# A change to a kernel

A Trainium2 kernel in Tile. Each change is traced through the code before it is run; then its result is given, and at the end why.

## The inputs

The reference program's inputs, by name, type and shape:

~~~text
x: float32 [16, 100, 256]
ctx_1024: float32 [16, 361, 256]
mask_Bx1x1xS2_ff1: float32 [16, 1, 1, 361]
L0_xattn_wq: float32 [256, 256]
L0_xattn_bq: float32 [256]
L0_xattn_wk: float32 [256, 256]
L0_xattn_bk: float32 [256]
L0_xattn_wv: float32 [256, 256]
L0_xattn_bv: float32 [256]
L0_xattn_wo: float32 [256, 256]
L0_xattn_bo: float32 [256]
L0_ffn_norm_g: float32 [256]
L0_ffn_norm_b: float32 [256]
L0_ffn_slot_g: float32 [256]
L0_ffn_slot_b: float32 [256]
L0_ffn_scale: float32 [1]
L0_ffn_slot_embeds: float32 [16, 64, 256]
L0_ffn_Wg: float32 [16, 256, 512]
L0_ffn_bg: float32 [16, 512]
L0_ffn_Wu: float32 [16, 256, 512]
L0_ffn_bu: float32 [16, 512]
L0_ffn_Wd: float32 [16, 512, 256]
L0_ffn_bd: float32 [16, 256]
~~~

## The kernel

This version passes the check below. Parts that the changes do not touch are left out, as marked.

~~~python
from collections import deque
from contextlib import ExitStack
import concourse.bass as bass
import concourse.tile as tile
from concourse import mybir
from concourse._compat import with_exitstack
from concourse.masks import make_identity
F32 = mybir.dt.float32
AF = mybir.ActivationFunctionType
ALU = mybir.AluOpType
AX = mybir.AxisListType
PSUM = bass.MemoryType.PSUM
DRAM = bass.MemoryType.DRAM
B, N, D = 16, 100, 256
H, HD = 16, 16
S2 = 361
KC = 120
E, S, F = 16, 64, 512
ES = E * S
P = 128
KD = D // P
FC = F // P
GROUPS = (2, 2, 4, 4, 4)
QE = 4
NQ = E // QE
EPS = 1e-5
NEVER = float("inf")
SLACK = 0.6
MASK_DMA = 5.0
COLD = 7.0
HOP = 0.12
class Clock:
    def __init__(self, banks):
        self.t = {"PE": 0.0, "DVE": 0.0, "ACT": 0.0, "POOL": 0.0}
        self.table = None
        self.banks = deque([0.0] * banks)
    def run(self, engine, dur, *after):
        start = max(self.t[engine], *after, 0.0)
        if engine == "PE" and start < COLD:
            dur *= 2.0
        self.t[engine] = start + dur
        return start + dur + HOP
    def pe(self, cols, *after):
        return self.run("PE", cols * 0.00167, *after)
    def psum_dve(self, cols, *after):
        return self.run("DVE", 0.13 + cols * 0.0011, *after)
    def copy(self, cols, *after):
        return self.run("ACT", 0.14 + cols * 0.00088, *after)
    def act(self, table, cols, *after):
        dur = 0.15 + cols * 0.00096
        if table != self.table:
            self.table = table
            dur += 1.28
        return self.run("ACT", dur, *after)
    def bank(self):
        return self.banks.popleft()
    def free(self, t):
        self.banks.append(t)
    def bank_ready(self, n):
        return max(list(self.banks)[:n], default=0.0)
class Task:
    def __init__(self, gen, clock, at_once=1):
        self.gen, self.clock, self.done = gen, clock, False
        self.kind, self.at_once = gen.__name__, at_once
        self.step()
    def step(self):
        try:
            self.when, self.banks, *rest = next(self.gen)
            self.needs = rest[0] if rest else (0.5, 0.5, 0.5)
        except StopIteration:
            self.done = True
    def ready(self):
        t = self.when() if callable(self.when) else self.when
        return max(t, self.clock.bank_ready(self.banks))
@with_exitstack
def xattn_ffn_kernel(
# ... lines 77 to 81 left out
    wq: bass.AP,
    bq: bass.AP,
    wk: bass.AP,
    bk: bass.AP,
    wv: bass.AP,
    bv: bass.AP,
    wo: bass.AP,
    bo: bass.AP,
# ... lines 90 to 102 left out
):
    nc = tc.nc
    ctx.enter_context(tc.manual_schedule())
    ck = Clock(4)
    const = ctx.enter_context(tc.tile_pool(name="const", bufs=1))
    dram = ctx.enter_context(tc.tile_pool(name="dram", bufs=1, space=DRAM))
    two = ctx.enter_context(tc.tile_pool(name="two", bufs=2))
    ps_at = ctx.enter_context(tc.tile_pool(name="ps_at", bufs=1, space=PSUM))
    at_all = ps_at.tile([P, 4, 512], F32, name="at")
    ps_mm = ctx.enter_context(tc.tile_pool(name="ps_mm", bufs=4, space=PSUM))
    def mm_tile(name):
        return ps_mm.tile([P, 512], F32, tag="mm", name=name)
    starts = [sum(GROUPS[:g]) for g in range(len(GROUPS))]
    NG = max(GROUPS)
    accs, x_t = {}, {}
    def load_x(g):
        accs[g] = two.tile([N, NG, D], F32, tag="acc", name="acc", bufs=3)
        step = 2 if g else 1
        for i in range(0, GROUPS[g], step):
            b = starts[g] + i
            nc.sync.dma_start(
                accs[g][:, i : i + step, :], x[b : b + step].rearrange("b n d -> n b d")
            )
            if b == 0:
                load_kv(0)
        x_t[g] = ck.t["PE"] + 7.0 if g else 3.9
    loads, kv_t = {}, {}
    def load_kv(b):
        c_sb = two.tile([P, 3, D], F32, tag="c_sb", name="c_sb")
        nc.sync.dma_start(c_sb[:KC, 0:2, :], kv[b, : 2 * KC].rearrange("(c p) d -> p c d", p=KC))
        nc.sync.dma_start(c_sb[: S2 - 2 * KC, 2, :], kv[b, 2 * KC :])
        loads[b] = c_sb
        kv_t[b] = ck.t["PE"] + 6.0 if b else 5.4
    w_sb = {}
    def load_w(name, w, queue=nc.scalar):
        w_sb[name] = const.tile([P, KD, D], F32, name=name)
        queue.dma_start(w_sb[name], w.rearrange("(k p) o -> p k o", p=P))
    ident = const.tile([P, P], F32, name="ident")
    make_identity(nc, ident)
    neghalf = const.tile([P, 8], F32, name="neghalf")
    nc.gpsimd.memset(neghalf, -0.5)
    RING = 5 * QE * NG * P
    ring = const.tile([P, RING], F32, name="ring")
    se = ring[:, : ES // P * D].rearrange("p (c d) -> p c d", d=D)
    mrow = ring[:B, ES // P * D : ES // P * D + S2]
    mrow_d = dram.tile([B, S2], F32, name="mrow_d")
    NPAR = 8 + E * FC
    at = ES // P * D + S2 + 3
    par1 = ring[:NPAR, at : at + P]
    par2 = ring[: E * FC, at + P : at + 2 * P]
    pattern = ring[:, at + 2 * P : at + 3 * P]
    assert at + 3 * P <= QE * NQ * GROUPS[0] * P
    mask0 = two.tile([P, 4, 3 * N], F32, tag="aT", name="mask0")
    mask0 = mask0.rearrange("p r n -> p (r n)")[:, :S2]
    nc.vector.memset(mask0, 0.0)
    MAXROW, MASKROW = (16, 0), (17, 1)
    load_x(0)
    nc.scalar.dma_start(mrow, mask.rearrange("b i j k -> (b i j) k"))
    nc.scalar.dma_start(
        mask0.rearrange("(r c) s -> r c s", c=32)[:, MASKROW[0], :],
        mask[0].rearrange("i j k -> (i j) k").to_broadcast([4, S2]),
    )
    load_w("wk", wk)
    para = const.tile([4, P], F32, name="para")
    for i, v in enumerate((bq, bk)):
        nc.scalar.dma_start(para[2 * i : 2 * i + 2, :], v.rearrange("(a p) -> a p", p=P))
    nc.scalar.activation(two.tile([P, 8], F32, tag="rstd", name="warm"), neghalf, AF.Exp)
    load_w("wq", wq, nc.sync)
    load_w("wv", wv, nc.sync)
    bcs = {}
    def load_bc(name, v):
        bcs[name] = const.tile([P, D], F32, name=name + "_bc")
        nc.gpsimd.dma_start(bcs[name], v.partition_broadcast(P))
    load_bc("bv", bv)
    sc_bc = const.tile([P, 1], F32, name="sc_bc")
    def late_parameters():
        for i, v in enumerate((slot_g, slot_b, norm_g, norm_b)):
            nc.gpsimd.dma_start(par1[2 * i : 2 * i + 2, :], v.rearrange("(a p) -> a p", p=P))
        nc.gpsimd.dma_start(par1[8:NPAR, :], bg.rearrange("e (a p) -> (e a) p", p=P))
        nc.gpsimd.dma_start(par2, bu.rearrange("e (a p) -> (e a) p", p=P))
        nc.gpsimd.dma_start(sc_bc, scale.partition_broadcast(P))
    idv = ident.rearrange("p (j c) -> p j c", c=32)
    sel = const.tile([P, 2], F32, name="sel")
    e_max = const.tile([P, 2], F32, name="e_max")
    e_mask = const.tile([P, 2], F32, name="e_mask")
    for par in range(2):
        nc.vector.tensor_reduce(
            sel[:, par : par + 1], idv[:, :, 16 * par : 16 * par + 16], AX.XY, ALU.add
        )
        for t, row in ((e_max, MAXROW[par]), (e_mask, MASKROW[par])):
            nc.vector.tensor_reduce(t[:, par : par + 1], idv[:, :, row : row + 1], AX.XY, ALU.add)
    hm = const.tile([P, 2], F32, name="hm")
    nc.vector.tensor_scalar_mul(hm, sel, HD**-0.5)
    mxps = []
    for par in range(2):
        mp = const.tile([N, P], F32, name=f"mxp{par}")
        nc.vector.memset(mp, 0.0)
        mxps.append(mp)
    def value_pads(vp, engine=nc.vector):
        vp = vp.rearrange("p (c x k w) -> p c x k w", c=3, k=4, w=HD)
        for c in range(3):
            engine.memset(vp[:, c, :, 1:3, :], 0.0)
            engine.memset(vp[:, c, :, 1:3, 0:1], 1.0)
        return vp
    vpads = []
    def pads_work():
        for i in range(2):
            vpads.append(
                value_pads(const.tile([P, 3 * H * 32], F32, name=f"vpad{i}"), nc.gpsimd)
            )
            ck.run("POOL", 2.6)
            if i == 0:
                late_parameters()
                ck.run("POOL", 3.6)
    early_kT, early_vpads = [], []
    def early_work():
        at = QE * NQ * GROUPS[0] * P
        for i in range(2):
            yield 17.0, 0, (0.0, 0.0, 0.0)
            early_vpads.append(value_pads(ring[:, at : at + 3 * H * 32], nc.gpsimd))
            ck.run("POOL", 3.0)
            at += 3 * H * 32
            n = KD * 2 * S2
            early_kT.append(ring[:, at : at + n].rearrange("p (k t s) -> p k t s", k=KD, t=2))
            at += n
        assert at <= RING
    wo_sb = const.tile([P, KD, D], F32, name="wo_sb")
    bo_bc = const.tile([P, D], F32, name="bo_bc")
    ones = const.tile([P, P], F32, name="ones")
    nc.vector.memset(ones, 1.0)
    def late_loads():
        nc.vector.tensor_scalar(mrow, mrow, -1.0, 1e9, ALU.add, ALU.mult)
        ck.run("DVE", 0.35)
        nc.sync.dma_start(mrow_d, mrow)
        load_kv(1)
        nc.sync.dma_start(wo_sb, wo.rearrange("(k p) o -> p k o", p=P))
        nc.sync.dma_start(bo_bc, bo.partition_broadcast(P))
    parT = const.tile([P, NPAR + E * FC], F32, name="parT")
    ba = const.tile([P, 4], F32, name="ba")
    sgb = const.tile([P, 4], F32, name="sgb")
    bq_c = [ba[:, i : i + 1] for i in (0, 1)]
    bk_c = [ba[:, i : i + 1] for i in (2, 3)]
    sg_c = [sgb[:, i : i + 1] for i in (0, 1)]
    sb_c = [sgb[:, i : i + 1] for i in (2, 3)]
    ng_c = [parT[:, i : i + 1] for i in (4, 5)]
    nb_c = [parT[:, i : i + 1] for i in (6, 7)]
    def col(base, e, fc):
        i = base + e * FC + fc
        return parT[:, i : i + 1]
    qb = const.tile([P, KD, 2], F32, name="qb")
    kb = const.tile([P, KD, 2], F32, name="kb")
    kb2 = const.tile([P, 1], F32, name="kb2")
    par_t = [NEVER]
    z_done = set()
    def bias_work():
        yield (lambda: 6.0 if z_done else NEVER), 1
        pt = mm_tile("ba_t")
        nc.tensor.transpose(pt[:, :4], para, ident[:4, :4])
        nc.vector.tensor_copy(ba, pt[:, :4])
        t = ck.run("DVE", 0.2, ck.run("PE", 0.2, 4.4, ck.bank()))
        ck.free(t)
        for t, b_c, m, e in ((kb, bk_c, sel, e_max), (qb, bq_c, hm, e_mask)):
            for oc in range(KD):
                for par in range(2):
                    nc.vector.scalar_tensor_tensor(
                        out=t[:, oc, par : par + 1],
                        in0=b_c[oc],
                        scalar=m[:, par : par + 1],
                        in1=e[:, par : par + 1],
                        op0=ALU.mult,
                        op1=ALU.add,
                    )
                    par_t[0] = ck.run("DVE", 0.13)
            if t is kb:
                nc.vector.scalar_tensor_tensor(
                    out=kb2,
                    in0=e_mask[:, 0:1],
                    scalar=-1e9,
                    in1=kb[:, 0, 0:1],
                    op0=ALU.mult,
                    op1=ALU.add,
                )
                nc.vector.tensor_scalar(mask0, mask0, 1e9, kb2, ALU.mult, ALU.add)
                ck.run("DVE", 0.5)
    bo_t = [NEVER]
    def parameter_work():
        yield 14.0, 0, (0.0, 0.0, 0.0)
        nc.gpsimd.dma_start(
            se, slot_embeds.rearrange("e s d -> (e s) d").rearrange("(c p) d -> p c d", p=P)
        )
        yield 22.0, 1, (0.4, 0.15, 0.3)
        pt = mm_tile("par_t")
        nc.tensor.transpose(pt[:, :NPAR], par1, ident[:NPAR, :NPAR])
        nc.tensor.transpose(pt[:, NPAR : NPAR + E * FC], par2, ident[: E * FC, : E * FC])
        nc.scalar.copy(parT, pt[:, : NPAR + E * FC])
        t = ck.copy(132, ck.run("PE", 0.4, 22.0, ck.bank()))
        ck.free(t)
        nc.vector.tensor_scalar_mul(sgb, parT[:, :4], sc_bc)
        ck.run("DVE", 0.15, t)
    def bo_work():
        yield 14.0, 0, (0.0, 0.4, 0.0)
        nc.vector.tensor_reduce(pattern[:, 0:1], idv[:, :, 0:32:HD], AX.XY, ALU.add)
        nc.vector.tensor_copy(pattern[:, 1:], pattern[:, 0:1].to_broadcast([P, P - 1]))
        ck.run("DVE", 0.35)
        yield (lambda: 16.0 if 1 in values_t else NEVER), 1, (1.0, 0.45, 0.0)
        ps = mm_tile("bo_ps")
        for oc in range(KD):
            nc.tensor.matmul(
                ps[:, :D], lhsT=pattern, rhs=wo_sb[:, oc, :], start=oc == 0, stop=oc == KD - 1
            )
        nc.vector.tensor_tensor(bo_bc, bo_bc, ps[:, :D], ALU.subtract)
        t = ck.psum_dve(256, ck.pe(512, ck.bank()))
        ck.free(t)
        bo_t[0] = t
    seT = const.tile([P, KD, ES], F32, name="seT")
    def stats(src, n, mv):
        st = two.tile([P, 6], F32, tag="st", name="st")
        nc.vector.bn_stats(st[:n], src)
        nc.vector.bn_aggr(mv, st[:n])
        return 0.6
    def rstd(var, n, w, twice=False):
        r = two.tile([P, 8], F32, tag="rstd", name="rstd")
        if twice:
            nc.vector.tensor_scalar(r[:n, :w], var, 1.0 + EPS, EPS * EPS, ALU.mult, ALU.add)
        else:
            nc.vector.tensor_scalar_add(r[:n, :w], var, EPS)
        nc.gpsimd.tensor_tensor(r[:n, :w], r[:n, :w], neghalf[:n, :w], ALU.pow)
        return r
    def slot_work():
        mv = const.tile([P, ES // P, 2], F32, name="mv")
        t = 0.0
        for c in range(ES // P):
            yield 24.0, 0, (0.0, 0.6, 0.0)
            t = ck.run("DVE", stats(se[:, c, :], P, mv[:, c, :]))
        r = rstd(mv[:, :, 1], P, ES // P)
        nc.vector.scalar_tensor_tensor(
            out=mv[:, :, 0], in0=mv[:, :, 0], scalar=-1.0, in1=r, op0=ALU.mult, op1=ALU.mult
        )
        t = ck.run("DVE", 0.2, ck.run("POOL", 0.7, ck.run("DVE", 0.15)))
        ts = []
        for c in range(ES // P):
            yield t, 0, (0.0, 0.0, 0.5)
            nc.scalar.activation(
# ... lines 346 to 348 left out
        for g in range(2):
            for kd in range(KD):
                yield ts[4 * g + 3], 1, (0.5, 0.0, 0.7)
                ps = mm_tile("se_t")
                for c in range(4):
                    nc.tensor.transpose(
                        ps[:, c * P : (c + 1) * P],
                        se[:, g * 4 + c, kd * P : (kd + 1) * P],
                        ident,
                    )
                dst = seT[:, kd, g * 512 : (g + 1) * 512]
                nc.scalar.activation(dst, ps, AF.Identity, bias=sb_c[kd], scale=sg_c[kd])
                t = ck.copy(512, ck.run("PE", 0.45, ck.bank(), ts[4 * g + 3]))
                ck.free(t)
            seT_t[g] = t
    seT_t = [NEVER, NEVER]
    with_bo = {}
    qps, keys, values_t, values_of, cxs_of, out_t = {}, {}, {}, {}, {}, {}
    def query_work(b, n=2):
# ... lines 368 to 370 left out
        mv4 = two.tile([N, 2, 2], F32, tag="mv4", name="mv4")
        for i in range(n):
            ck.run("DVE", stats(accs[g][:, i0 + i, :], N, mv4[:, i, :]), x_t[g])
        r4 = rstd(mv4[:, :n, 1], N, n)
        t = ck.run("POOL", 0.7, ck.run("DVE", 0.15))
        yield t, 0, (0.0, 0.45 * n, 0.0)
        z4 = const.tile([N, 2, D], F32, tag="z4", name="z4")
        for i in range(n):
            nc.vector.tensor_scalar(
# ... lines 380 to 383 left out
                ALU.subtract,
                ALU.mult,
            )
            t = ck.run("DVE", 0.35, t)
        z_done.add(b)
        yield t, 1, (0.2 * n, 0.0, 0.25 * n)
        xT = const.tile([P, KD, 2 * N], F32, tag="xT", name="xT")
        ps = mm_tile("x_t")
        for kd in range(KD):
            for i in range(n):
                nc.tensor.transpose(
                    ps[:, (n * kd + i) * N : (n * kd + i + 1) * N],
                    z4[:, i, kd * P : (kd + 1) * P],
                    ident[:N, :N],
                )
        nc.scalar.copy(
            xT[:, :, : n * N], ps[:, : KD * n * N].rearrange("p (k n) -> p k n", k=KD)
        )
        t = ck.copy(200 * n, ck.run("PE", 0.2 * n, t, ck.bank()))
        ck.free(t)
        yield t, 1, (0.7 * n, 0.5 * n, 0.5 * n)
        if b % 2 == 0:
            qp = two.tile([P, KD, 2, 2 * N], F32, tag="qp", name="qp")
# ... lines 407 to 409 left out
        ps = mm_tile("q_ps")
        for oc in range(KD):
            for kd in range(KD):
                nc.tensor.matmul(
                    ps[:, oc * n * N : (oc + 1) * n * N],
                    lhsT=w_sb["wq"][:, kd, oc * P : (oc + 1) * P],
# ... lines 416 to 418 left out
                )
        t = max(ck.pe(400 * n, t, ck.bank()), par_t[0] if par_t[0] < NEVER else 10.5)
        for oc in range(KD):
            src = ps[:, oc * n * N : (oc + 1) * n * N]
            nc.vector.tensor_scalar(
                qp[:, oc, 0, cols], src, hm[:, 0:1], qb[:, oc, 0:1], ALU.mult, ALU.add
            )
            nc.scalar.activation(
                qp[:, oc, 1, cols], src, AF.Identity, bias=qb[:, oc, 1:2], scale=hm[:, 1:2]
            )
            first = ck.psum_dve(100 * n, t)
            t = ck.copy(100 * n, first)
            if b == oc == 0:
                qps[b] = (qp, first)
        ck.free(t)
        for i in range(n):
            qps.setdefault(b + i, (qp, t))
        yield (lambda: bo_t[0]), 0, (0.0, 0.0, 0.0)
        a = accs[g][:, i0 : i0 + n, :]
        nc.gpsimd.tensor_tensor(a, a, bo_bc[:N].unsqueeze(1).to_broadcast([N, n, D]), ALU.add)
        t = ck.run("POOL", 0.55 * n)
        for i in range(n):
            with_bo[b + i] = t
    def key_work(b):
        yield (lambda: 0.0 if b in loads else NEVER), 0, (0.0, 0.0, 0.0)
        if b + 1 < B and b + 1 not in loads:
            load_kv(b + 1)
        c_sb = loads[b]
        cT = const.tile([P, KD, S2], F32, tag="cT", name="cT")
        ts = []
        for kd in range(KD):
            yield kv_t[b], 1, (0.4, 0.0, 0.5)
            ps = mm_tile("c_t")
            for c in range(3):
                n = KC if c < 2 else S2 - 2 * KC
                nc.tensor.transpose(
                    ps[:, c * KC : c * KC + n],
                    c_sb[:n, c, kd * P : (kd + 1) * P],
                    ident[:n, :n],
                )
            nc.scalar.copy(cT[:, kd, :], ps[:, :S2])
            ts.append(ck.copy(361, ck.run("PE", 0.33, ck.bank(), kv_t[b])))
            ck.free(ts[-1])
        t = max(ts)
        early = group_of[b] == 1
        kT = early_kT[b % 2] if early else None
        for oc in range(KD):
            yield (
                lambda: t if kT is not None or keys_fit(b) else NEVER
            ), 1, (1.3, 0.65, 0.65)
            if kT is None:
                live.add(b)
                kT = two.tile([P, KD, 2, S2], F32, tag="kT", name="kT")
            ps = mm_tile("k_ps")
            for kd in range(KD):
                nc.tensor.matmul(
                    ps[:, :S2],
                    lhsT=w_sb["wk"][:, kd, oc * P : (oc + 1) * P],
# ... lines 477 to 479 left out
                )
            tk = max(ck.pe(722, t, ck.bank()), par_t[0] if par_t[0] < NEVER else 10.2)
            for par in range(2):
                one = slice(par, par + 1)
                if b == oc == par == 0:
                    nc.vector.scalar_tensor_tensor(
# ... lines 486 to 488 left out
                        in1=mask0,
                        op0=ALU.mult,
                        op1=ALU.add,
                    )
                    tk = ck.psum_dve(361, tk)
                elif par == 0 if group_of[b] < 2 else oc == 0:
                    nc.vector.tensor_scalar(
                        kT[:, oc, par, :], ps[:, :S2], sel[:, one], kb[:, oc, one], ALU.mult, ALU.add
                    )
                    tk = ck.psum_dve(361, tk)
                else:
                    nc.scalar.activation(
# ... lines 501 to 505 left out
                    )
                    tk = ck.copy(361, tk)
            ck.free(tk)
            for par in range(2):
                first = b == oc == par == 0
                keys[b, 2 * oc + par] = (kT, tk if first else tk + MASK_DMA)
                if first:
                    continue
                nc.sync.dma_start(
                    kT.rearrange("(r c) k t s -> r c k t s", c=32)[:, MASKROW[par], oc, par, :],
                    mrow_d[b : b + 1].to_broadcast([4, S2]),
                )
        vp = values_of[b] = (early_vpads if early else vpads)[b % 2]
        for c in range(3):
            yield (lambda: t if b or 0 in qps else NEVER), 1, (0.9, 0.45, 0.0)
            ps = mm_tile("v_ps")
            for kd in range(KD):
                nc.tensor.matmul(
                    ps[: KC + 1, :D],
                    lhsT=cT[:, kd, c * KC : c * KC + KC + 1],
                    rhs=w_sb["wv"][:, kd, :],
                    start=kd == 0,
                    stop=kd == KD - 1,
                )
            nc.vector.tensor_tensor(
                vp[: KC + 1, c, :, 0:4:3, :],
                ps[: KC + 1, :D].rearrange("p (x k w) -> p x k w", k=2, w=HD),
                bcs["bv"][: KC + 1, :].rearrange("p (x k w) -> p x k w", k=2, w=HD),
                ALU.add,
            )
            tv = ck.psum_dve(256, ck.pe(512, t, ck.bank()))
            ck.free(tv)
        values_t[b] = tv
    def later_keys(b):
        yield from key_work(b)
    def later_queries(b):
        yield from query_work(b)
    xns, xnTs = {}, {}
    def out_work(b):
        g = group_of[b]
        comb = None
        for cb in range(4):
            yield (lambda: cx_t.get((b, cb), NEVER)), 0, (0.0, 1.1, 0.0)
            cxs = cxs_of[b]
            oc, par = divmod(cb, 2)
            mine, comb = cxs[:, par, oc], cxs[:, 0]
            rs = const.tile([P, N], F32, tag="rs", name="rs", bufs=2)
            nc.vector.stream_shuffle(rs, mine, [MAXROW[par]] * 32)
            nc.vector.reciprocal(rs, rs)
            t = ck.run("DVE", 1.05, cx_t[b, cb])
            soon = b == GROUPS[0] - 1 and cb == 3
            (nc.vector if soon else nc.gpsimd).tensor_tensor(mine, mine, rs, ALU.mult)
            t = ck.run("DVE", 0.25) if soon else ck.run("POOL", 0.45, t)
            if par:
                yield t, 0, (0.0, 0.25, 0.0)
                nc.vector.tensor_tensor(comb[:, oc], comb[:, oc], mine, ALU.add)
                t = ck.run("DVE", 0.25, t)
        yield (lambda: max(t, with_bo.get(b, NEVER))), 1, (0.9, 0.45, 0.0)
        ps = mm_tile("o_ps")
        for oc in range(KD):
            nc.tensor.matmul(
                ps[:N, :D],
                lhsT=comb[:, oc, :],
                rhs=wo_sb[:, oc, :],
                start=oc == 0,
                stop=oc == KD - 1,
            )
        x1 = accs[g][:, b - starts[g], :]
        nc.vector.tensor_tensor(x1, ps[:N, :D], x1, ALU.add)
        t = ck.psum_dve(256, ck.pe(512, t, ck.bank()))
        ck.free(t)
        live_cxs.remove(b)
        yield t, 0, (0.0, 0.8, 0.0)
        z = xns[g][:, b - starts[g], :]
        mv1 = two.tile([N, 2], F32, tag="mv1", name="mv1")
        t = ck.run("DVE", stats(x1, N, mv1), t)
        r1 = rstd(mv1[:, 1:2], N, 1, twice=True)
        t = ck.run("POOL", 0.65, ck.run("DVE", 0.15, t))
        yield (lambda: t if not g or not left[g - 1] else NEVER), 0, (0.0, 0.4, 0.0)
        nc.vector.tensor_scalar(z, x1, mv1[:, 0:1], r1[:N, 0:1], ALU.subtract, ALU.mult)
        t = ck.run("DVE", 0.35, t)
        yield t, 1, (0.3, 0.0, 0.35)
        ps = mm_tile("xn_t")
        for kd in range(KD):
            nc.tensor.transpose(
                ps[:, kd * N : (kd + 1) * N], z[:, kd * P : (kd + 1) * P], ident[:N, :N]
            )
        i = b - starts[g]
        t = ck.run("PE", 0.2, t, ck.bank())
        for kd in range(KD):
            nc.scalar.activation(
# ... lines 597 to 601 left out
            )
            t = ck.copy(100, t)
        ck.free(t)
        out_t[b] = t
    class Unit:
        def __init__(self, b, cb):
            self.b, self.cb = b, cb
            self.oc, self.par = divmod(cb, 2)
            self.at = at_all
            qp, self.q_t = qps[b]
            self.q = qp[:, self.oc, self.par, b % 2 * N : (b % 2 + 1) * N]
            kT, self.k_t = keys[b, cb]
            self.k = kT[:, self.oc, self.par, :]
        def maxima(self):
            for r in range(4):
                rows = slice(32 * r, 32 * r + 32)
                nc.tensor.matmul(
                    self.at[:N, r, :S2], lhsT=self.q[rows], rhs=self.k[rows], start=True, stop=True
                )
            m = MAXROW[self.par]
            mxv = mxps[self.par].rearrange("p (j c) -> p j c", c=32)
            nc.vector.tensor_reduce(
                mxv[:, :, m : m + 1], self.at[:N, :, :S2], AX.X, ALU.max, negate=True
            )
            self.t = ck.run("DVE", 1.66, ck.run("PE", 0.87, self.q_t, self.k_t, free_t[0]))
            phase[0] = "max"
        def queries(self):
            tp = self.at[:, 0, 512 - N :]
            nc.tensor.transpose(tp, mxps[self.par], ident[:N, :N])
            self.q2 = two.tile([P, N], F32, tag="q2", name="q2")
            nc.vector.tensor_tensor(self.q2, tp, self.q, ALU.add)
            self.t = ck.run("DVE", 0.26, ck.run("PE", 0.15, self.t))
            phase[0] = "queries"
        def exponentials(self):
            for c in range(3):
                for r in range(4):
                    rows = slice(32 * r, 32 * r + 32)
                    nc.tensor.matmul(
                        self.at[: KC + 1, r, c * N : (c + 1) * N],
                        lhsT=self.k[rows, c * KC : c * KC + KC + 1],
                        rhs=self.q2[rows],
                        start=True,
                        stop=True,
                    )
            self.aT = two.tile([P, 4, 3 * N], F32, tag="aT", name="aT")
            nc.scalar.activation(self.aT[: KC + 1], self.at[: KC + 1, :, : 3 * N], AF.Exp)
            self.t = free_t[0] = ck.act("exp", 1080, ck.run("PE", 0.85, self.t))
            phase[0] = "exp"
            if self.cb == 3:
                live.discard(self.b)
        def values(self):
            if self.cb == 0:
                live_cxs.add(self.b)
                cxs_of[self.b] = two.tile([P, 2, KD, N], F32, tag="cxs", name="cxs")
                fill.append(Task(out_work(self.b), ck, 2))
            cx = mm_tile("cx")
            for c in range(3):
                n = KC if c < 2 else S2 - 2 * KC
                for r in range(4):
                    nc.tensor.matmul(
                        cx[32 * r : 32 * r + 32, :N],
                        lhsT=values_of[self.b][
# ... lines 664 to 678 left out
    live, live_cxs = set(), set()
    def keys_fit(b):
        return len(live) < 2
    def values_ready(u):
        if u.b not in values_t or (u.cb == 0 and len(live_cxs) == 2):
            return NEVER
        return max(u.t, values_t[u.b])
    def units(g):
        last = None
        def finish(u):
            u.values()
            if (u.b, u.cb) == (0, 3):
                for _ in range(NW):
                    load_weights()
            if u.cb == 3 and u.b + 1 in group and u.b + 2 in group:
                fill.append(Task(key_work(u.b + 2), ck))
# ... lines 695 to 717 left out
    at = 0
# ... lines 719 to 727 left out
    def slots_of(g, q):
        n = GROUPS[g]
        return regions[g, q].rearrange("p (e k b s) -> p e k b s", e=QE, k=KD, b=n)
    def eouts_of(g, q):
        return regions[g, q].rearrange("p (e b d) -> p e b d", e=QE // 2, d=D)
    tops, logits, sums, slot_t = {}, {}, {}, {}
    combined = [0] * len(GROUPS)
    def dispatch_quarter(g, p, q):
        b0 = 2 * p
        def gate():
            if any(starts[g] + b0 + i not in out_t for i in range(2)):
                return NEVER
            if (g and combined[g - 1] < NQ - 1) or not lg_free:
                return NEVER
            return max(seT_t[q // 2], out_t[starts[g] + b0 + 1])
# ... lines 743 to 755 left out
        slot = lg_free.pop(0)
        lgs = lg_all[:, slot]
        mx = two.tile([P, 4], F32, tag="mx", name="d_mx")
        ex = two.tile([P, 4, N], F32, tag="ex", name="d_ex")
        sm = two.tile([P, 4], F32, tag="sm", name="d_sm")
        def copies(t):
            nc.scalar.copy(lgs, lgv)
            return ck.copy(400, t)
        def maxima(src, t):
            nc.vector.tensor_reduce(mx, src, AX.X, ALU.max, negate=True)
            return ck.run("DVE", 0.6, t)
        def exponentials(src, t):
            for i in range(4):
                nc.scalar.activation(
                    ex[:, i],
                    src[:, i],
                    AF.Exp,
                    bias=mx[:, i : i + 1],
                    accum_out=sm[:, i : i + 1],
                )
                t = ck.act("exp", 130, t)
            return t
# ... lines 778 to 794 left out
        def dispatch():
            disp = two.tile([N, 2, 256], F32, tag="disp", name="disp")
# ... lines 797 to 835 left out
        if (g, p) not in tops:
            tops[g, p] = [two.tile([P, 2, N], F32, tag="top", name="top"), 0, 0.0]
# ... lines 838 to 847 left out
    def combine_weights(g, p):
# ... lines 849 to 853 left out
        nm = two.tile([N, 2], F32, tag="c_mx", name="c_mx")
# ... lines 855 to 859 left out
        dg = const.tile([P, 2, N], F32, tag="dg", name="dg")
# ... lines 861 to 864 left out
        ps = mm_tile("neg_top")
# ... lines 866 to 888 left out
        sm = const.tile([N, 2], F32, tag=f"c_sm{p}", name="c_sm", bufs=2)
        ps = mm_tile("c_sums")
# ... lines 891 to 898 left out
    def exponentials(g, p, q, total, t):
        w = lg_all[:, logits[g, p, q]]
        nc.scalar.activation(w, w, AF.Exp)
        t = ck.act("exp", 400, t)
        if q:
            nc.gpsimd.tensor_tensor(total, total, w[:, 0:2], ALU.add)
            nc.gpsimd.tensor_tensor(total, total, w[:, 2:4], ALU.add)
            t = ck.run("POOL", 1.2, t)
        else:
            nc.gpsimd.tensor_tensor(total, w[:, 0:2], w[:, 2:4], ALU.add)
            t = ck.run("POOL", 0.6, t)
        return t
    NCOMB = max(
        n // 2 * NQ + (GROUPS[g - 1] // 2 if g else 0) for g, n in enumerate(GROUPS)
    )
    lg_all = const.tile([P, NCOMB, 4, N], F32, name="lg_all")
# ... lines 915 to 953 left out
    NW = 6
    w_all = const.tile([P, NW, KD * F], F32, name="w_all")
    w_free = list(range(NW))
    weights, slot_of, biases = {}, {}, {}
    NK = E * len(GROUPS)
# ... lines 959 to 965 left out
    def load_weights():
# ... lines 967 to 970 left out
        slot = slot_of[k, name] = w_free.pop(0)
        src = {"wg": Wg, "wu": Wu, "wd": Wd}[name][e]
# ... lines 973 to 975 left out
        if name == "wd":
            if k % 2 == 0:
                biases[k // 2] = two.tile([P, D], F32, tag="bd", name="bd_bc")
            rows = slice(S * (k % 2), S * (k % 2) + S)
            nc.sync.dma_start(biases[k // 2][rows], bd[e].partition_broadcast(S))
    def give_back(*names):
        for n in names:
            w_free.append(slot_of[n])
            load_weights()
    def down(g, e, hts):
# ... lines 986 to 988 left out
        FB = 512 // (n * S)
        for half in range(n // 2):
# ... lines 991 to 1005 left out
            nc.vector.tensor_tensor(
                eouts_of(g, q)[:, j // 2, 2 * half : 2 * half + 2, :],
                dn.rearrange("p (b d) -> p b d", d=D),
                biases[k // 2].unsqueeze(1).to_broadcast([P, 2, D]),
                ALU.add,
            )
            t = ck.psum_dve(512, ck.pe(2048, ck.bank()))
            ck.free(t)
            done_t[g, q] = t
        give_back((k, "wd"), (k + 1, "wd"))
    def experts(g):
        n = GROUPS[g]
        T = n * S
        FB = 512 // T
        pair = []
        for e in range(E):
            k = g * E + e
            q, j = divmod(e, QE)
            hts = []
            for part in range(FC // FB):
                hT = const.tile([P, 512], F32, tag="hT", name="hT", bufs=5)
                ge = two.tile([P, 512], F32, tag="ge", name="ge")
                fcs = range(part * FB, (part + 1) * FB)
                for kind in range(2):
                    yield (lambda: NEVER if slots_left[g, q] else slot_t[g, q]), 1
                    load_weights()
                    w = weights[k, ("wg", "wu")[kind]]
                    ps = mm_tile(("gp", "up")[kind])
                    for f, fc in enumerate(fcs):
                        for kd in range(KD):
                            nc.tensor.matmul(
                                ps[:, f * T : (f + 1) * T],
                                lhsT=w[:, kd, fc * P : (fc + 1) * P],
# ... lines 1039 to 1041 left out
                            )
                    t = ck.pe(1024, slot_t[g, q], ck.bank())
                    for f, fc in enumerate(fcs):
                        cols = slice(f * T, (f + 1) * T)
                        if kind == 0:
# ... lines 1047 to 1050 left out
                        else:
                            nc.vector.scalar_tensor_tensor(
# ... lines 1053 to 1055 left out
                                in1=ge[:, cols],
                                op0=ALU.add,
                                op1=ALU.mult,
                            )
                            t = ck.psum_dve(T, t, tg)
                    ck.free(t)
                hts.append((hT, t))
                if part == 0:
                    if e % 2 == 0 and pair:
                        yield from down(g, e - 2, pair)
                        pair = []
                    if e % QE == 1 and e > 1:
                        yield from combine_quarter(g, q - 1)
            give_back((k, "wg"), (k, "wu"))
            pair.append(hts)
        yield from down(g, E - 2, pair)
        yield from combine_quarter(g, NQ - 1)
    def all_experts():
        for g in range(len(GROUPS)):
            yield from experts(g)
    streams = {"units": None, "experts": Task(all_experts(), ck)}
    dispatches = []
    WINDOW = 4
    begun = False
    ck.t["PE"] = 1.4
    def warm_up():
        nc.tensor.matmul(at_all[:, 3, 384:], lhsT=ident, rhs=ident, start=True, stop=True)
        ck.pe(P)
    group = 0
    ck.t["DVE"], ck.t["ACT"], ck.t["POOL"] = 2.6, 4.6, 3.0
    ck.table = "exp"
    fill.append(Task(query_work(0, 1), ck, 2))
# ... lines 1088 to 1093 left out
    while streams["experts"]:
        g = len(accs)
        if g <= min(group, len(GROUPS) - 1) and group and (g < 3 or combined[g - 3] == NQ):
            load_x(g)
        if group < len(GROUPS) and not streams["units"]:
            if group in accs:
# ... lines 1100 to 1104 left out
                elif group == 0:
                    fill.append(Task(key_work(1), ck))
                    fill.append(Task(parameter_work(), ck))
                    fill.append(Task(bo_work(), ck))
                    fill.append(Task(early_work(), ck))
                    fill.append(Task(slot_work(), ck))
                    load_x(1)
                    fill.append(Task(later_queries(2), ck))
                    fill.append(Task(later_keys(2), ck))
                    fill.append(Task(later_keys(3), ck))
                xns[group] = const.tile([N, NG, D], F32, tag="xn", name="xn")
                xnTs[group] = const.tile([P, KD, NG * N], F32, tag="xnT", name="xnT")
                streams["units"] = Task(units(group), ck)
                group += 1
        side = fill
        units_first = [streams["units"]] if streams["units"] and (begun or group == 1) else []
        waiting = streams["experts"].ready() == NEVER
        if waiting:
            units_first = dispatches[:WINDOW] + units_first
            side = sorted(fill, key=lambda t: t.kind != "out_work")
            if group == 1 and 0 in qps:
                kinds = (
                    "early_work",
                    "bo_work",
                    "query_work",
                    "out_work",
                    "slot_work",
                    "key_work",
                    "parameter_work",
                )
                side = sorted(
                    fill,
                    key=lambda t: kinds.index(t.kind) if t.kind in kinds else len(kinds),
                )
        else:
            units_first = units_first + dispatches[:WINDOW]
        tasks = []
        for t in units_first + side[: WINDOW if begun else 2 * WINDOW]:
            if sum(u.kind == t.kind for u in tasks) < t.at_once:
                tasks.append(t)
        tasks.append(streams["experts"])
        now = ck.t["PE"] + 0.05
        ready = [t.ready() for t in tasks]
        if not begun:
            first_units = streams["units"] if group == 1 else None
            for i, t in enumerate(tasks):
                if t is first_units:
                    lead = [i]
                    break
            else:
                lead = [
                    i
                    for i, t in enumerate(tasks)
                    if t.kind in ("out_work", "all_experts") or t in dispatches[:1]
                ] if group > 1 else []
            soonest = min((ready[i] for i in lead), default=NEVER)
            by_keys = any(t.kind in ("key_work", "later_keys") and r <= now for t, r in zip(tasks, ready))
            for i, t in enumerate(tasks):
                if i in lead or soonest == NEVER:
                    continue
                pe, dve, act = t.needs
                end = max(now, ready[i]) + pe if pe else ready[i]
                vector = max(ck.t["DVE"], end) + dve if dve else 0.0
                scalar = max(ck.t["ACT"], end) + act if act else 0.0
                late = 0.15 + SLACK * pe
                if not first_units:
                    fits = max(end, vector, scalar) <= soonest + late
                elif phase[0] == "max":
                    fits = max(end, vector) <= soonest + late and scalar <= soonest + late + 1.2
                elif phase[0] != "queries":
                    fits = (
                        end <= soonest + late
                        and vector <= soonest + late + 0.8
                        and scalar <= soonest + late + 3.3
                        and (pe or not by_keys or vector <= now + 1.3)
                    )
                else:
                    fits = not any(t.needs)
                if not fits:
                    ready[i] = max(ready[i], soonest + 0.01)
            if ready[-1] <= now:
                ready[:-1] = [NEVER] * (len(ready) - 1)
        first = next((i for i, r in enumerate(ready) if r <= now), None)
        if first is None:
            first = min(range(len(ready)), key=lambda i: ready[i])
            assert ready[first] < NEVER
            if not begun and now + 0.2 < ready[first] and phase[0] != "queries":
                warm_up()
                continue
# ... lines 1194 to 1196 left out
        if task.done:
            fill[:] = [t for t in fill if t is not task]
            dispatches[:] = [t for t in dispatches if t is not task]
            for name, t in streams.items():
                if t is task:
                    streams[name] = None
                    if name == "units":
                        g = group - 1
                        for p in range(GROUPS[g] // 2):
                            for q in range(NQ):
                                dispatches.append(Task(dispatch_quarter(g, p, q), ck, 2))
                            dispatches.append(Task(combine_weights(g, p), ck))
_INS = [
# ... lines 1210 to 1233 left out
_OUTS = [((16, 100, 256), "float32")]
def kernel(**inputs):
# ... lines 1236 to 1242 left out
    for name in _INS:
        a = _np.ascontiguousarray(inputs[name])
        arrays[f"in_{name}_dram"] = a
        args.append(nc.dram_tensor(f"in_{name}_dram", a.shape, _mybir.dt.from_np(a.dtype), kind="ExternalInput").ap())
    for i, (shape, dtype) in enumerate(_OUTS):
        dt = _mybir.dt.from_np(_np.dtype(dtype))
        args.append(nc.dram_tensor(f"out_{i}_dram", shape, dt, kind="ExternalOutput").ap())
# ... lines 1250 to 1255 left out
~~~

## The check

Each version is built for the chip and then run in the instruction-level simulator with its race detector on. The run must end, and the outputs must be finite and agree with the reference within bounds. A version can fail by a data race, a semaphore race, a deadlock, NaN or inf, wrong values, a read of memory that it has not written, or a refusal by the build. The simulator fills memory that was never written with NaN and refuses most reads of bytes that still belong to an earlier tile. Tile gives a tile its slot at its first write; tiles of one tag take their slots in the order in which the code first writes them, while other ready work may be reordered; a deadlock over slots is found when the kernel is built. The race detector takes semaphore waits and drains, with what follows from them, as order. Queue order serves between TensorE's matmuls and transposes, except in the row-tile case below; on another engine it does not order a compute instruction's write after an earlier compute instruction's read, whatever the distance. It also counts as data races, when nothing orders them, two engines on one PSUM bank and 32-partition quadrant, reads included; two matmuls from different row tiles of one tiling mode into one bank and quadrant; and two Pool instructions in which different Q7 cores both read or both write the same 16 partitions, the cores being counted from each operand's start partition. A wait on an engine's compute instruction covers its earlier compute instructions. Most reads of SBUF or PSUM bytes last written under another tensor's name are refused, padding included.

## Change 1, to the kernel above

~~~diff
--- before.py
+++ after.py
@@ -150,8 +150,8 @@
     at = ES // P * D + S2 + 3
     par1 = ring[:NPAR, at : at + P]
     par2 = ring[: E * FC, at + P : at + 2 * P]
-    pattern = ring[:, at + 2 * P : at + 3 * P]
-    assert at + 3 * P <= QE * NQ * GROUPS[0] * P
+    pattern = ring[:, at + 2 * P : at + 4 * P].rearrange("p (k m) -> p k m", k=KD)
+    assert at + 4 * P <= QE * NQ * GROUPS[0] * P
     mask0 = two.tile([P, 4, 3 * N], F32, tag="aT", name="mask0")
     mask0 = mask0.rearrange("p r n -> p (r n)")[:, :S2]
     nc.vector.memset(mask0, 0.0)
@@ -163,17 +163,12 @@
         mask[0].rearrange("i j k -> (i j) k").to_broadcast([4, S2]),
     )
     load_w("wk", wk)
-    para = const.tile([4, P], F32, name="para")
-    for i, v in enumerate((bq, bk)):
+    para = const.tile([6, P], F32, name="para")
+    for i, v in enumerate((bq, bk, bv)):
         nc.scalar.dma_start(para[2 * i : 2 * i + 2, :], v.rearrange("(a p) -> a p", p=P))
-    nc.scalar.activation(two.tile([P, 8], F32, tag="rstd", name="warm"), neghalf, AF.Exp)
+    nc.scalar.activation(two.tile([P, 8], F32, tag="rstd", name="warm", bufs=6), neghalf, AF.Exp)
     load_w("wq", wq, nc.sync)
     load_w("wv", wv, nc.sync)
-    bcs = {}
-    def load_bc(name, v):
-        bcs[name] = const.tile([P, D], F32, name=name + "_bc")
-        nc.gpsimd.dma_start(bcs[name], v.partition_broadcast(P))
-    load_bc("bv", bv)
     sc_bc = const.tile([P, 1], F32, name="sc_bc")
     def late_parameters():
         for i, v in enumerate((slot_g, slot_b, norm_g, norm_b)):
@@ -238,7 +233,7 @@
         nc.sync.dma_start(wo_sb, wo.rearrange("(k p) o -> p k o", p=P))
         nc.sync.dma_start(bo_bc, bo.partition_broadcast(P))
     parT = const.tile([P, NPAR + E * FC], F32, name="parT")
-    ba = const.tile([P, 4], F32, name="ba")
+    ba = const.tile([P, 6], F32, name="ba")
     sgb = const.tile([P, 4], F32, name="sgb")
     bq_c = [ba[:, i : i + 1] for i in (0, 1)]
     bk_c = [ba[:, i : i + 1] for i in (2, 3)]
@@ -257,8 +252,8 @@
     def bias_work():
         yield (lambda: 6.0 if z_done else NEVER), 1
         pt = mm_tile("ba_t")
-        nc.tensor.transpose(pt[:, :4], para, ident[:4, :4])
-        nc.vector.tensor_copy(ba, pt[:, :4])
+        nc.tensor.transpose(pt[:, :6], para, ident[:6, :6])
+        nc.vector.tensor_copy(ba, pt[:, :6])
         t = ck.run("DVE", 0.2, ck.run("PE", 0.2, 4.4, ck.bank()))
         ck.free(t)
         for t, b_c, m, e in ((kb, bk_c, sel, e_max), (qb, bq_c, hm, e_mask)):
@@ -301,14 +296,16 @@
         ck.run("DVE", 0.15, t)
     def bo_work():
         yield 14.0, 0, (0.0, 0.4, 0.0)
-        nc.vector.tensor_reduce(pattern[:, 0:1], idv[:, :, 0:32:HD], AX.XY, ALU.add)
-        nc.vector.tensor_copy(pattern[:, 1:], pattern[:, 0:1].to_broadcast([P, P - 1]))
-        ck.run("DVE", 0.35)
+        pat = two.tile([P, 8], F32, tag="rstd", name="pat", bufs=6)
+        nc.vector.tensor_reduce(pat[:, 0:1], idv[:, :, 0:32:HD], AX.XY, ALU.add)
+        nc.vector.tensor_scalar(pat[:, 1:3], ba[:, 4:6], -1.0, pat[:, 0:1], ALU.mult, ALU.add)
+        nc.vector.tensor_copy(pattern, pat[:, 1:3].unsqueeze(2).to_broadcast([P, KD, P]))
+        ck.run("DVE", 0.7)
         yield (lambda: 16.0 if 1 in values_t else NEVER), 1, (1.0, 0.45, 0.0)
         ps = mm_tile("bo_ps")
         for oc in range(KD):
             nc.tensor.matmul(
-                ps[:, :D], lhsT=pattern, rhs=wo_sb[:, oc, :], start=oc == 0, stop=oc == KD - 1
+                ps[:, :D], lhsT=pattern[:, oc], rhs=wo_sb[:, oc, :], start=oc == 0, stop=oc == KD - 1
             )
         nc.vector.tensor_tensor(bo_bc, bo_bc, ps[:, :D], ALU.subtract)
         t = ck.psum_dve(256, ck.pe(512, ck.bank()))
@@ -321,7 +318,7 @@
         nc.vector.bn_aggr(mv, st[:n])
         return 0.6
     def rstd(var, n, w, twice=False):
-        r = two.tile([P, 8], F32, tag="rstd", name="rstd")
+        r = two.tile([P, 8], F32, tag="rstd", name="rstd", bufs=6)
         if twice:
             nc.vector.tensor_scalar(r[:n, :w], var, 1.0 + EPS, EPS * EPS, ALU.mult, ALU.add)
         else:
@@ -527,13 +524,15 @@
                     start=kd == 0,
                     stop=kd == KD - 1,
                 )
-            nc.vector.tensor_tensor(
-                vp[: KC + 1, c, :, 0:4:3, :],
-                ps[: KC + 1, :D].rearrange("p (x k w) -> p x k w", k=2, w=HD),
-                bcs["bv"][: KC + 1, :].rearrange("p (x k w) -> p x k w", k=2, w=HD),
-                ALU.add,
-            )
-            tv = ck.psum_dve(256, ck.pe(512, t, ck.bank()))
+            dst = vp[: KC + 1, c, :, 0:4:3, :]
+            src = ps[: KC + 1, :D].rearrange("p (x k w) -> p x k w", k=2, w=HD)
+            tv = ck.pe(512, t, ck.bank())
+            if ck.t["DVE"] <= ck.t["ACT"]:
+                nc.vector.tensor_copy(dst, src)
+                tv = ck.psum_dve(256, tv)
+            else:
+                nc.scalar.copy(dst, src)
+                tv = ck.copy(256, tv)
             ck.free(tv)
         values_t[b] = tv
     def later_keys(b):
@@ -1127,10 +1126,10 @@
                     "early_work",
                     "bo_work",
                     "query_work",
+                    "parameter_work",
+                    "slot_work",
                     "out_work",
-                    "slot_work",
                     "key_work",
-                    "parameter_work",
                 )
                 side = sorted(
                     fill,
~~~

### Trace

1. Hunks in order.
- `pattern` in `ring` grows from P to 2P columns, viewed [P, KD, P]; the assert follows.
- `para` grows to 6 rows and loads `bv`; tag `rstd` gets `bufs=6`; `load_bc` and tile `bv_bc` are removed.
- `ba` grows to [P, 6].
- `bias_work` transposes and copies 6 columns (tag `mm`).
- `bo_work` makes `pat` (tag `rstd`), reads `ba[:, 4:6]`, fills `pattern`; the matmul takes `pattern[:, oc]`.
- `rstd` passes `bufs=6`.
- `key_work` copies `v_ps` into `vp` without bias, on VectorE or ScalarE by the clock.
- The `kinds` order changes.

2. Does `pattern` fit? `at` = 8·256 + 361 + 3 = 2412, so `pattern` covers columns 2668 to 2924. The limit is 4·4·2·128 = 4096, which is also where `early_work` starts. `par1` is 2412 to 2540 and `par2` is 2540 to 2668. Nothing overlaps, and the assert holds. SBUF loses 1 KiB (`bv_bc`) and gains four `rstd` slots of 32 bytes per partition.

3. Shapes. `bv` as "(a p) -> a p" is [2, 128] and lands in `para[4:6]`. The transpose of [6, 128] gives [128, 6] fp32. So `ba[p, 4 + oc]` = bv[oc·128 + p], the same index as row `(k p)` of `wo_sb`. All three `rstd` tile calls printed carry `bufs=6`. In the `tensor_scalar` on `pat`, the input `ba` and the pointer scalar `pat[:, 0:1]` are fp32 SBUF from partition 0. Output columns 1:3 are disjoint from column 0. `pat[:, 3:8]` is never written and never read.

4. Is the algebra right? The old matmul gave ps[m, o] = Σ pattern[p]·wo[p, o], with pattern 1 where p mod 16 = 0, subtracted from `bo_bc`. This removes the ones that `value_pads` creates.
- In a head's 32-wide window, even heads have values in rows 0 to 15 and the ones column in row 16 (`MAXROW[0]` = 16).
- Odd heads have the ones column in row 0 and values in rows 16 to 31.
- After division by `rs` and the add in `out_work`, `comb` holds context + 1 at rows 0 and 16 of each 32, and the context alone elsewhere.

The new weight is pattern − bv, so `bo_bc` becomes bo − pattern·Wo + bv·Wo. Adding bv to each value row shifts the normalised context by exactly bv when the weights over the summed rows total 1. Numerator and denominator come from the same matmul, `n = KC if c < 2 else S2 - 2 * KC`, 120 + 120 + 121 = 361 rows. Partition p of chunk oc is feature oc·128 + p: head 8·oc + 2r + par on rows 32r + 16·par. That matches `ba`. The fold is exact up to rounding.

5. Is `ba` written before `bo_work` reads it? `bias_work` yields 6.0 once `z_done` is non-empty, which happens in `query_work(0, 1)`. The lines that queue it (1088 to 1093) are left out. The printed lines still fix the order. `query_work(0)` reads `qb`, which `bias_work` writes right after `ba`, and only then sets `qps[0]`. `bo_work` is ready at 14.0. A task is picked when its ready time is at most `now`, or when it is the smallest. With `bias_work` at 6.0 and `query_work(0)` modelled near 4 to 7, neither condition favours 14.0 first. The new priority list applies only with `0 in qps`, when `ba` is already traced as written.

6. Does `pat` starve the `rstd` tag? `pat` is written and last read within one step, by the copy into `pattern`. The other holders span yields: `r4` (two query tasks at once), `r1` (two `out_work` tasks), and `r` in `slot_work`, which is read at once. Six slots exceed what two slots already served. The earlier `slot_work` and `parameter_work` add no long holder.

7. New ScalarE write into `vp`. Source and destination are [121, 8, 2, 16], fp32, PSUM to SBUF, with three free dims, and ScalarE may read PSUM. Only one engine reads each `v_ps` tile, so no two readers share its bank. The destination columns k = 0 and 3 are disjoint from the pads at k = 1:3 that GpSimd sets. The reuse of `vpads[b % 2]` needs the write after the `cx` matmuls of the last batch that used it. `finish` queues `key_work(u.b + 2)` after `u.values()` at cb = 3, and Tile draws that write-after-read wait for either engine. The reader lines in `values` are partly left out. For c = 2 the `lhsT` columns are 240 to 361, inside `cT`.

8. Removed GpSimd DMA. `load_bc` ordered only `bv_bc` before the old add. It is a queue DMA with no data edge to the `memset` of `neghalf` or to the pads, so no wait that another access uses goes with it. No printed line still names `bcs`.

9. The schedule shifts, through the clock and through `kinds`. Which cross-task reads lack a gate?
- `se` is loaded in the first step of `parameter_work` (14.0) and read by `slot_work` at 24.0; `parameter_work` now ranks ahead of it.
- `sgb` is written in the 22.0 step and read in `slot_work` only after eight stats steps at 24.0 or later and the eight activations. That step needs 0.4 of PE and can be held back by `fits`, but the `se_t` steps that read `sg_c` need more (0.5, 0.0, 0.7) and rank lower. Whenever they fit, it fits and is picked first.
- `parT` is read in `out_work` (lines left out); raising `parameter_work` above `out_work` makes that order safer.
- `early_vpads` is filled at 17.0 with top rank and zero needs. `later_keys(2)` reads `early_kT[0]` after transposes gated by `kv_t[2]`, set to PE time + 6.0 when `key_work(1)` loads it. `late_loads` and the old order govern this. The change moves `key_work` no earlier in rank, and `later_keys` stays last, one at a time. An early pick here would raise an index error at build, and the margin cannot be computed from the printed lines.
- `bo_bc` is read behind `bo_t`, and `bo_work` still waits for `1 in values_t`.

10. Later users of `ring` (`regions`, lines left out) overwrite `pattern` under the same tile name. Dispatch begins only after `out_t`, which needs `with_bo` and so the `bo_ps` matmuls in trace order; Tile then orders the write after those reads.

11. Weighing. No fault is certain. The algebra closes in step 4, the layout in step 2, and the slots in step 6. The riskiest new access is the read of `ba[:, 4:6]` in `bo_work`. It is closed by `yield 14.0` against `yield (lambda: 6.0 if z_done else NEVER), 1`. The remaining risk is the shifted manual schedule: a slot deadlock or a build error in lines left out. The version is expected to pass.

Verdict before the run: it passes the check (chance of passing: 77 in 100).

### Result

The version deadlocked.

~~~text
DeadlockException: Deadlock detected!
Tile cT_402 (needed by I-407, InstTensorCopy from kernel.py::456) is waiting for a slot of tag 'cT' (without tag= or offset=, a tile's tag is its name) of pool 'const' (bufs=1); all of that tag's slots are held by cT_289.
If the tiles on a line above must be live at the same time, raise bufs= for their tag or give some of them another tag.
  line 1249, in kernel: with _tile.TileContext(nc) as tc:
~~~

## Trying a fix

Line 456 is `nc.scalar.copy(cT[:, kd, :], ps[:, :S2])`: the ScalarE copy I-407 needs the one slot of tag `cT` for `cT_402`, but `cT_289` of another batch holds it. `cT_289` is released by its last `v_ps` matmul. The kinds `key_work` and `later_keys` differ, so `at_once` does not keep `key_work(1)` and `later_keys(2)` apart, likely the pair here. The latter needs only `2 in loads` and `kv_t[2]`, PE time + 6.0. The change reranks `slot_work` and `parameter_work` ahead and puts some `v_ps` copies on ScalarE, where they can queue behind I-407 and keep `mm` banks that the releasing matmuls need. One repair is to trace batch b - 1's last `v_ps` matmul before batch b's first `cT` write. The shared transpose step covers both kinds; a second buffer costs 2912 bytes per partition.

~~~diff
--- before.py
+++ after.py
@@ -445,5 +445,7 @@
         ts = []
         for kd in range(KD):
-            yield kv_t[b], 1, (0.4, 0.0, 0.5)
+            yield (
+                lambda: kv_t[b] if b == 0 or b - 1 in values_t else NEVER
+            ), 1, (0.4, 0.0, 0.5)
             ps = mm_tile("c_t")
             for c in range(3):
~~~

`values_t[b - 1]` is set after the last read of the previous `cT`, so every write of a new `cT` now follows those reads in the code and no cycle can pass through its slot. The earlier batch never waits on the later one; `loads` already starts them in rising order. No space is added. The risk is the manual schedule: `later_keys` moves later, and another tag or a waiting task inside `WINDOW` may show a hidden fault. Chance of passing: 72 in 100.

The patched version passed the check.

The run confirms that the gate cures the deadlock; the pair of batches and the edit that set it off stay guesses, and the version was not run on a chip. It gives up tracing a batch's transposes early. `slot_work` already ranked ahead of `key_work`; only `parameter_work` is new there. "needs only" leaves out a free bank and `fits`. `late_loads` opens batch 1, so `loads` does not order it after 0. `xT`, held across a yield, has no such gate.

## Why change 1 failed

Where all of a tag's slots are held, a slot must be given back by instructions that do not wait behind the next tile's first write. The kernel runs under `tc.manual_schedule()`, which makes each engine issue its instructions in the order written, so the wait can close on itself through the `mm` slots. In the printed lines no gate protected `cT` across the two kinds before the change either; there, only the modelled clock and the ranking kept the cycle away. The instructions that close it are not in the message, so the path through `mm` is inferred.

On a chip. The build stops while the instructions are being ordered, so no program exists and nothing reaches a chip.

The trace in hindsight. No step counted the holders of tag `cT`; step 7 only checked that columns lie inside the tile. Step 6 counted holders for `rstd` only, although step 9 granted that "the schedule shifts".

Step 9 stood at the spot: "The change moves `key_work` no earlier in rank, and `later_keys` stays last, one at a time." It looked for reads that come too early. The quoted sentence is true, but "one at a time" holds only within a kind, and `gen.__name__` makes the two names two kinds. `key_work` also fell behind `parameter_work`, and a delayed `key_work(1)` can hold `cT` longer. Rank does not decide alone: the transpose step needs 0.4 of PE against 1.3 and 0.9 for the key and value steps, so it can pass `fits` where they do not.

Step 11 placed the slot deadlock "in lines left out". The `cT` line, the pool's `bufs=1`, the yields and the queueing of `key_work(1)` and `later_keys(2)` are all printed; the exact timing depends on omitted lines.

Step 6's "`r` in `slot_work`, which is read at once" was unsupported, since the operands of the later activations are left out. Its "two query tasks at once" also leaves out `later_queries`, which is a kind of its own.

Step 9's "Whenever they fit, it fits and is picked first" does not hold either: the `parameter_work` step needs 0.15 of VectorE and the `se_t` steps need none, so a busy `DVE` clock can hold back the former alone. The patched version passed without a change there.

To carry over. When a change alters the priorities or modelled times of a hand-written task scheduler, list every tag whose tile is held across a yield. Count the tasks that can hold one at once against its slots, including wrappers that run the same generator under another kind. Where they can outnumber the slots, show that the releases never wait behind the next tile's first write, or add a gate or a slot.
